# A change to a kernel

A Trainium2 kernel in raw Bass. Each change is traced through the code before it is run; then its result is given, and at the end why.

## The inputs

From the reference program:

~~~python
kernel_name = 'mk_gnn_resnorm_d4_gnn_r8_476dd4'
~~~

The reference program's inputs, by name, type and shape:

~~~text
x: float32 [12500, 32]
src: int32 [400000]
dst: int32 [400000]
edge_attr_2: float32 [400000, 2]
edge_attr_32: float32 [400000, 32]
edge_type_4: int32 [400000]
L0_gnn_W1: float32 [32, 64]
L0_gnn_b1: float32 [64]
L0_gnn_W2: float32 [64, 32]
L0_gnn_b2: float32 [32]
L0_gnn_Wg: float32 [32, 32]
L0_gnn_bg: float32 [32]
L1_gnn_weight: float32 [9, 32, 32]
L1_gnn_root_w: float32 [32, 32]
L1_gnn_root_b: float32 [32]
L2_gnn_w1_W: float32 [32, 32]
L2_gnn_w1_b: float32 [32]
L2_gnn_w2_W: float32 [32, 32]
L2_gnn_w2_b: float32 [32]
L2_gnn_a: float32 [1, 32]
L3_gnn_W1: float32 [96, 64]
L3_gnn_b1: float32 [64]
L3_gnn_W2: float32 [64, 32]
L3_gnn_b2: float32 [32]
~~~

## The kernel

This version passes the check below. Parts that the changes do not touch are left out, as marked.

~~~python
from contextlib import ExitStack
import concourse.bass as bass
from concourse import mybir
F32 = mybir.dt.float32
I32 = mybir.dt.int32
BF16 = mybir.dt.bfloat16
ALU = mybir.AluOpType
ACT = mybir.ActivationFunctionType
AX = mybir.AxisListType
N, E, D, H = 12500, 400000, 32, 64
P = 128
EPP = E // P
NP, NJ = 125, 100
T = 25
SLOTS = 5
LOOPS = EPP // (T * SLOTS)
T1 = 5
# ... lines 18 to 25 stand in the diff
def repeat(eng, count):
    def build(body):
        body(0)
        with eng.Fori(1, count) as i:
            body(i)
    return build
def wait(eng, sem, value):
    if not isinstance(value, int) or value > 0:
        eng.wait_ge(sem, value)
class Chain:
    def __init__(self, eng, sem):
        self.eng, self.sem, self.n, self.base = eng, sem, 0, None
# ... lines 38 to 44 left out
        self.n, self.per = 0, per_iteration
# ... lines 46 to 49 left out
class Pools:
    live = []
    def __init__(self, nc, stack, tag):
        self.nc, self.stack, self.tag = nc, stack, tag
    def sb(self, name, shape, dt=F32):
        return self.stack.enter_context(self.nc.sbuf_tensor(f"{self.tag}_{name}", shape, dt))
    def ps(self, name, shape):
        return self.stack.enter_context(self.nc.psum_tensor(f"{self.tag}_{name}", shape, F32))
    def sem(self, name):
        self.live.append(self.nc.alloc_semaphore(name=f"{self.tag}_{name}"))
        return self.live[-1]
    def sems(self, name, n=SLOTS):
        return [self.sem(f"{name}{k}") for k in range(n)]
# ... lines 63 to 66 left out
def by_partition(ap, parts=P):
    return ap.rearrange("(p t) f -> p t f", p=parts)
def spread(ap, shape):
    return ap.to_broadcast(shape)
def stage_indices(act, src, idx, idx_ready, gathered, tiles, loops):
    @repeat(act, loops)
    def _(i):
        for b in range(SLOTS):
            wait(act, gathered[b], i * (16 * tiles))
            act.activation(idx[:, b, :], src[:, bass.ds(i * (SLOTS * tiles) + b * tiles, tiles)],
                           ACT.Copy).then_inc(idx_ready[b], 1)
# ... lines 78 to 92 left out
def store_running(sp, running, run_rows, scanned, stored, loops):
    @repeat(sp, loops)
    def _(i):
        for b in range(SLOTS):
            wait(sp, scanned[b], i + 1)
            sp.dma_start(run_rows[:, bass.ds(i * (SLOTS * T) + b * T, T), :], running[:, b]).then_inc(stored[b], 16)
# ... lines 99 to 207 stand in the diff
        m = Pools(nc, stack, f"carry{g.phase}")
        g.phase += 1
        ps = m.ps("ps", [P, 4, 512])
        tail_t, state = m.sb("tail_t", [r, P]), m.sb("state", [r, P + 1])
        head = m.sb("head", [P, w])
        tail_max, max_t = m.sb("tail_max", [P, r]), m.sb("max_t", [r, P])
        max_state, drift = m.sb("max_state", [r, P + 1]), m.sb("drift", [r, 2, P])
# ... lines 215 to 222 stand in the diff
            def _(pe):
                if soft:
                    pe.wait_ge(prepared, 1)
                    pe.transpose(ps[0:r, 1, 0:P], tail_max[:, :], g.ident[:, :])
                pe.transpose(ps[0:r, 0, 0:P], tail[:, 0:r], g.ident[:, :]).then_inc(turned, 1)
# ... lines 228 to 230 left out
                pe.transpose(ps[:, 2, 0:r], state[:, 0:P], g.ident[0:r, 0:r]).then_inc(back, 1)
            @block.scalar
            def _(act):
                if soft:
                    act.wait_ge(exp_in, 1)
                    act.activation(drift[:, :, :], drift[:, :, :], ACT.Exp).then_inc(exp_out, 1)
                    act.wait_ge(exp_in, 2)
                    act.activation(fade[:, :], fade[:, :], ACT.Exp).then_inc(exp_out, 1)
            @block.vector
            def _(dve):
# ... lines 241 to 271 left out
                else:
# ... lines 273 to 278 left out
                    dve.scalar_tensor_tensor(head[:, 0:r], ps[:, 2, 0:r], fade[:, 1:2], head[:, 0:r],
                                             ALU.mult, ALU.add).then_inc(head_ok, 1)
            @block.gpsimd
            def _(pool):
                rows = run_dram[0:E + P, 0:w]
                pool.indirect_dma_start(head[:, :], None, rows, bass.IndirectOffsetOnAxis(
                    ap=g.head_idx[:, 0:1], axis=0)).then_inc(head_in, 16)
                pool.wait_ge(head_ok, 1)
# ... lines 287 to 296 stand in the diff
    chain(dve.tensor_scalar(scratch[:, :], scratch[:, :], MAGIC, None, ALU.add))
    chain(dve.tensor_scalar(scratch[:, :], scratch[:, :], -MAGIC, None, ALU.add))
    chain(dve.tensor_copy(high[:, :], scratch[:, :]))
    chain(dve.scalar_tensor_tensor(low[:, :], scratch[:, :], -float(NJ), ids, ALU.mult, ALU.add))
def mark(dve, hot, b, steps, high, low, at):
# ... lines 302 to 305 left out
def count(pe, counts, hot, b):
    for t in range(T):
        last = pe.matmul(counts, hot[:, b, 0:NP, t], hot[:, b, NP:NP + NJ, t], start=False, stop=False,
                         skip_group_check=True)
    return last
def prepare(nc, g, a):
    with ExitStack() as stack:
# ... lines 313 to 315 left out
        nothing = m.sb("nothing", [P, NP], BF16)
# ... lines 317 to 320 left out
        stage, turned, hid = m.sb("stage", [NP, GJ * D]), m.sb("turned", [P, NP]), m.sb("hid", [H + 1, GJ * NP])
        counts = m.ps("counts", [NP, 512])
        turn_ps, hid_ps, h0_ps, small_ps = (m.ps(n, [P, 512]) for n in ("turn_ps", "hid_ps", "h0_ps", "small_ps"))
# ... lines 324 to 456 left out
                def _(i):
                    for b in range(SLOTS):
                        k, n = b % 2, b // 2
                        wait(dve, used[k], i * (3 - k) + n if n else i * (3 - k))
                        mark(dve, hot, k, g.steps, g.high, g.low, i * (SLOTS * T) + b * T).then_inc(marked[k], 1)
# ... lines 462 to 466 left out
                dve.tensor_scalar(g.norm_src[:, :], counts[:, 0:NJ], 1.0, None, ALU.add).then_inc(s["root_in"], 1)
# ... lines 468 to 474 left out
        sent = m.sem("sent")
        with nc.Block() as block:
            @block.sync
            def _(sp):
                for dram, rows in pairs:
                    sp.dma_start(by_partition(dram, NP), rows).then_inc(sent, 16)
                sp.wait_ge(sent, 16 * len(pairs))
def gcn_edges(nc, g):
    with ExitStack() as stack:
        m = Pools(nc, stack, "gcn")
        idx = m.sb("idx", [P, SLOTS, T], I32)
        rows, running = m.sb("rows", [P, SLOTS, T, D]), m.sb("running", [P, SLOTS, T, D])
        hot, nothing = m.sb("hot", [P, 2, NP + NJ, T], BF16), m.sb("nothing", [P, NP], BF16)
# ... lines 488 to 490 left out
        prepared, counted, zeroed, link, ends_in = (m.sem(n) for n in ("prepared", "counted", "zeroed", "link", "ends_in"))
# ... lines 492 to 498 left out
        with nc.Block() as block:
            @block.scalar
            def _(act):
                stage_indices(act, g.src, idx, idx_ready, gathered, T, LOOPS)
            @block.gpsimd
            def _(pool):
                pool.memset(below[:, :], 1.0).then_inc(below_ok, 1)
                pool.wait_ge(below_ok, 1)
                pool.affine_select(out=below[:, :], in_=below[:, :], compare_op=ALU.is_gt, fill=0.0,
                                   base=0, pattern=[[1, NP]], channel_multiplier=-1).then_inc(below_ok, 1)
                gather_rows(pool, g.table[:, 0:D], rows, idx, idx_ready, scanned, gathered, T, LOOPS)
# ... lines 510 to 515 left out
                def _(i):
                    for b in range(SLOTS):
                        sp.dma_start(fill[:, bass.ds(i * (SLOTS * T * D) + b * T * D, T * D)],
                                     zero_slot[:, :]).then_inc(zeroed, 16)
                        wait(sp, scanned[b], i + 1)
                        sp.dma_start(run_rows[:, bass.ds(i * (SLOTS * T) + b * T, T), :],
                                     running[:, b]).then_inc(stored[b], 16)
# ... lines 523 to 530 left out
                def _(i):
                    for b in range(SLOTS):
                        k, n = b % 2, b // 2
                        wait(pe, marked[k], i * (3 - k) + n + 1)
                        count(pe, counts[:, 0:NJ], hot, k).then_inc(used[k], 1)
# ... lines 536 to 544 left out
            def _(dve):
# ... lines 546 to 607 left out
                chain(dve.tensor_scalar(work[:, :], work[:, :], float(E), None, ALU.add))
                chain(dve.tensor_tensor(cum[:, :], cum[:, :], g.deg[:, :], ALU.subtract))
                chain(dve.tensor_tensor(cum[:, :], cum[:, :], work[:, :], ALU.subtract))
                chain(dve.tensor_tensor(cum[:, :], cum[:, :], g.mask[:, :], ALU.mult))
# ... lines 612 to 657 stand in the diff
        idx = m.sb("idx", [P, SLOTS, T1], I32)
        rows = m.sb("rows", [P, SLOTS, T1, K1 * D])
# ... lines 660 to 662 left out
        place = m.sb("place", [P, EPP + T, 2])
        coef = m.sb("coef", [P, T, 2, 3])
        placed, link, scanned, stored, based, halved = (
            m.sem(n) for n in ("placed", "link", "scanned", "stored", "based", "halved"))
        idx_ready, gathered, slot_free = (m.sems(n) for n in ("idx_ready", "gathered", "slot_free"))
        with nc.Block() as block:
# ... lines 669 to 686 left out
            def _(pool):
                gather_rows(pool, g.spline_rows, rows, idx, idx_ready, slot_free, gathered, T1, LOOPS1)
# ... lines 689 to 694 left out
                def _(i):
                    wait(sp, scanned, i + 1)
                    sp.dma_start(run_rows[:, bass.ds(i * T, T), :], running[:, 0]).then_inc(stored, 16)
                sp.wait_ge(stored, 16 * LOOPS1)
            @block.vector
            def _(dve):
# ... lines 701 to 715 left out
                def _(i):
# ... lines 717 to 734 left out
                    for f in range(D):
                        last = dve.tensor_tensor_scan(
                            running[:, 0, :, f], g.keep[:, bass.ds(i * T, T)], msg[:, :, f],
                            running[:, 1, T - 1, f:f + 1], ALU.mult, ALU.add)
                    last.then_inc(scanned, 1)
                    wait(dve, scanned, i + 1)
                    chain(dve.tensor_copy(running[:, 1, T - 1, :], running[:, 0, T - 1, :]))
# ... lines 742 to 773 stand in the diff
        idx = m.sb("idx", [P, SLOTS, T], I32)
        rows, running = m.sb("rows", [P, SLOTS, T, D + 1]), m.sb("running", [P, SLOTS, T, D + 2])
        top, drift, weighted = m.sb("top", [P, T + 1]), m.sb("drift", [P, 2, T]), m.sb("weighted", [P, T, D + 1])
        score = m.sb("score", [P, T])
        idx_ready, gathered, scanned, stored = (m.sems(n) for n in ("idx_ready", "gathered", "scanned", "stored"))
        link, exp_in, exp_out = m.sem("link"), m.sem("exp_in"), m.sem("exp_out")
        with nc.Block() as block:
# ... lines 781 to 785 left out
                def _(i):
                    for b in range(SLOTS):
                        wait(act, gathered[b], (i + 1) * (16 * T))
                        stage_ahead(act, g, idx, idx_ready, T, i + 1, b)
                        wait(act, exp_in, i * SLOTS + b + 1)
                        act.activation(drift[:, :, :], drift[:, :, :], ACT.Exp).then_inc(exp_out, 1)
            @block.gpsimd
            def _(pool):
                gather_rows(pool, g.att_rows, rows, idx, idx_ready, scanned, gathered, T, LOOPS)
            @block.sync
            def _(sp):
                store_running(sp, running, by_partition(g.run[0:E, 0:D + 2]), scanned, stored, LOOPS)
                finish_stores(sp, stored, LOOPS)
            @block.vector
            def _(dve):
# ... lines 801 to 805 left out
                def _(i):
                    chain.loop(i, 8 * SLOTS)
                    for b in range(SLOTS):
                        at = i * (SLOTS * T) + b * T
                        before = (b - 1) % SLOTS
# ... lines 811 to 824 left out
                        wait(dve, scanned[before], i + 1 if b else i)
                        chain(dve.tensor_copy(running[:, b, :, D + 1], top[:, 1:T + 1]))
                        for f in range(D + 1):
                            last = dve.tensor_tensor_scan(
                                running[:, b, :, f], drift[:, 0, :], weighted[:, :, f],
                                running[:, before, T - 1, f:f + 1], ALU.mult, ALU.add)
                        last.then_inc(scanned[b], 1)
                        wait(dve, scanned[b], i + 1)
# ... lines 833 to 887 stand in the diff
    GROUPS = SLOTS * PER
    with ExitStack() as stack:
        m = Pools(nc, stack, "edge_mlp")
        idx = m.sb("idx", [P, SLOTS, T], I32)
        rows = m.sb("rows", [P, SLOTS, T, H])
# ... lines 893 to 899 left out
        (started, turned, turned_sb, product, summed, hid_turned, hid_turned_sb, valued, value_sb, first) = (
            m.sem(n) for n in ("started turned turned_sb product summed hid_turned hid_turned_sb valued value_sb "
                               "first").split())
        with nc.Block() as block:
            @block.sync
            def _(sp):
                places = by_partition(g.fill_rows[0:E, :])
                attrs = by_partition(a["edge_attr_32"])
                run_rows = by_partition(g.run[0:E, 0:D])
# ... lines 909 to 914 left out
                def _(i):
                    for b in range(SLOTS):
                        wait(sp, scanned[b], i + 1)
                        sp.dma_start(run_rows[:, bass.ds(i * (SLOTS * T) + b * T, T), :],
                                     running[:, b]).then_inc(stored[b], 16)
                        load(i, b, (i + 1) * (SLOTS * T) + b * T)
# ... lines 921 to 926 left out
            def _(pool):
                pool.indirect_dma_start(x_dst[:, SLOTS - 1, T - 1, :], None, g.table[:, 0:D],
                                        bass.IndirectOffsetOnAxis(ap=g.first_dst[:, 0:1], axis=0)).then_inc(first, 16)
                gather_rows(pool, g.mlp_rows, rows, idx, idx_ready, scanned, gathered, T, LOOPS)
# ... lines 931 to 1020 left out
            def _(dve):
# ... lines 1022 to 1025 left out
                def _(i):
# ... lines 1027 to 1045 left out
                    def maximum(b):
                        at, before = i * (SLOTS * T) + b * T, (b - 1) % SLOTS
# ... lines 1048 to 1050 left out
                        for f in range(D):
                            last = dve.tensor_tensor_scan(
                                running[:, b, :, f], g.pen[:, bass.ds(at, T)], value[:, b % 2, :, f],
                                running[:, before, T - 1, f:f + 1], ALU.add, ALU.max)
                        last.then_inc(scanned[b], 1)
                    spread_rows(0)
                    for s in range(GROUPS + 5):
                        if s % PER == 0 and s // PER + 1 < SLOTS:
                            spread_rows(s // PER + 1)
                        if 0 <= s - 1 < GROUPS:
                            add_source(s - 1)
                        if 0 <= s - 5 < GROUPS and (s - 5) % PER == PER - 1:
                            maximum((s - 5) // PER)
# ... lines 1064 to 1089 stand in the diff
    g = Globals()
    g.phase = 0
    Pools.live.clear()
    with ExitStack() as stack:
# ... lines 1094 to 1096 left out
        g.ident = m.sb("ident", [P, P])
        g.x = m.sb("x", [NP, NJ, D])
        g.rooted = m.sb("rooted", [NP, NJ, D])
        g.end_idx, g.start_idx, g.node_id = (m.sb(n, [NP, NJ], I32) for n in ("end_idx", "start_idx", "node_id"))
        g.mask, g.pen_node, g.deg = (m.sb(n, [NP, NJ]) for n in ("mask", "pen_node", "deg"))
        g.norm_src = m.sb("norm_src", [NP, NJ])
        g.stat = m.sb("stat", [NP, 2, NJ])
        g.head_idx, g.first_dst, g.iota_e = (m.sb(n, [P, 1], I32) for n in ("head_idx", "first_dst", "iota_e"))
        g.keep_row, g.pen_row = m.sb("keep_row", [D + 2, P]), m.sb("pen_row", [D + 2, P])
        g.tail = m.sb("tail", [P, D + 2])
        g.zeros = m.sb("zeros", [P, D + 2])
        g.score_w = m.sb("score_w", [P, D])
        g.bias = m.sb("bias", [P, 6, H])
        g.wg, g.w_s, g.w_a = (m.sb(n, [P, GJ, D]) for n in ("wg", "w_s", "w_a"))
        g.w_p, g.w_d, g.w_e = (m.sb(n, [P, GJ, H]) for n in ("w_p", "w_d", "w_e"))
        g.w_v = m.sb("w_v", [P, 2, D])
        g.w_y = m.sb("w_y", [P, GJ, (K1 + 1) * D])
        dram = lambda name, shape: nc.dram_tensor(name, shape, F32, kind="Internal").ap()
        g.table = dram("node_rows", (N, D))
        g.spline_rows = dram("spline_rows", (N, K1 * D))
        g.att_rows = dram("att_rows", (N, D + 1))
        g.mlp_rows = dram("mlp_rows", (N, H))
        g.fill_rows = dram("fill_rows", (E + N, D))
# ... lines 1120 to 1122 left out
            g.h0 = f.sb("h0", [NP, NJ, D])
# ... lines 1124 to 1152 left out
        sent = Pools(nc, stack, "spare").sem("sent")
        with nc.Block() as block:
            @block.sync
            def _(sp):
                sp.dma_start(g.run[E:E + P, :], g.zeros[:, 0:D]).then_inc(sent, 16)
                sp.wait_ge(sent, 16)
# ... lines 1159 to 1175 left out
~~~

## The check

Each version is built for the chip and then run in the instruction-level simulator with its race detector on. The run must end, and the outputs must be finite and agree with the reference within bounds. A version can fail by a data race, a semaphore race, a deadlock, NaN or inf, wrong values, a read of memory that it has not written, or a refusal by the build. The simulator fills memory that was never written with NaN and refuses most reads of bytes that still belong to an earlier tile.

## Change 1, to the kernel above

~~~diff
--- before.py
+++ after.py
@@ -18,8 +18,9 @@
 LOOPS1 = EPP // (T1 * SLOTS)
 K1 = 9
 GJ = 4
-UNROLL = 5
-NLOOPS = NJ // (GJ * UNROLL)
+CHUNKS = 5
+CJ = NJ // CHUNKS
+GROUPS = CJ // GJ
 BIG = 1e38
 MAGIC = 12582912.0
 EPS = 1e-5
@@ -99,109 +100,208 @@
 def finish_stores(sp, stored, loops):
     for b in range(SLOTS):
         sp.wait_ge(stored[b], 16 * loops)
-def layer_norm(dve, act, chain, x, tmp, stat, sem_var, sem_std):
-    wide = [NP, NJ, D]
-    chain(dve.tensor_reduce(stat[:, 0, :], x[:, :, :], AX.X, ALU.add))
-    chain(dve.tensor_scalar(stat[:, 0, :], stat[:, 0, :], 1.0 / D, None, ALU.mult))
-    chain(dve.tensor_tensor(x[:, :, :], x[:, :, :], spread(stat[:, 0, :, None], wide), ALU.subtract))
-    chain(dve.tensor_tensor(tmp[:, :, :], x[:, :, :], x[:, :, :], ALU.mult))
-    chain(dve.tensor_reduce(stat[:, 1, :], tmp[:, :, :], AX.X, ALU.add))
-    dve.tensor_scalar(stat[:, 1, :], stat[:, 1, :], 1.0 / D, EPS, ALU.mult, ALU.add).then_inc(sem_var, 1)
-    dve.wait_ge(sem_std, 1)
-    chain(dve.reciprocal(stat[:, 1, :], stat[:, 1, :]))
-    chain(dve.tensor_tensor(x[:, :, :], x[:, :, :], spread(stat[:, 1, :, None], wide), ALU.mult))
-def norm_root(act, stat, sem_var, sem_std):
-    act.wait_ge(sem_var, 1)
-    act.activation(stat[:, 1, :], stat[:, 1, :], ACT.Sqrt).then_inc(sem_std, 1)
-def node_linear(nc, tag, ident, terms, width, sink, table=None):
+def layer_norm(dve, chain, g, cols, tmp, var_ok, std_ok, n, done):
+    wide = [NP, CJ, D]
+    x, mean, var = g.x[:, cols, :], g.stat[:, 0, cols], g.stat[:, 1, cols]
+    chain(dve.tensor_reduce(mean, x, AX.X, ALU.add))
+    chain(dve.tensor_scalar(mean, mean, 1.0 / D, None, ALU.mult))
+    chain(dve.tensor_tensor(x, x, spread(g.stat[:, 0, cols, None], wide), ALU.subtract))
+    chain(dve.tensor_tensor(tmp[:, cols, 0:D], x, x, ALU.mult))
+    chain(dve.tensor_reduce(var, tmp[:, cols, 0:D], AX.X, ALU.add))
+    dve.tensor_scalar(var, var, 1.0 / D, EPS, ALU.mult, ALU.add).then_inc(var_ok, 1)
+    dve.wait_ge(std_ok, n + 1)
+    chain(dve.reciprocal(var, var))
+    dve.tensor_tensor(x, x, spread(g.stat[:, 1, cols, None], wide), ALU.mult).then_inc(done, 1)
+class Linear:
+    def __init__(self, terms, width):
+        self.terms, self.width, self.wide = terms, width, width * GJ > 512
+def node_phase(nc, g, tag, run_rows, rows, before, linear, take, after, finish=None, table=None, sends=(),
+               root_first=None, place=None):
     with ExitStack() as stack:
         m = Pools(nc, stack, tag)
-        nt = len(terms)
-        bank = 512
-        stage = m.sb("stage", [NP, 2, nt, GJ * D])
-        turned = m.sb("turned", [P, 2, nt, NP])
-        turn_ps = m.ps("turn_ps", [P, 2, bank])
-        out_w = bank if width > 128 else width
-        nslot = 1 if width > 128 else 2
-        out_all = m.ps("out_ps", [NP, nslot, GJ * out_w if width > 128 else bank])
-        out_ps = out_all[:, :, 0:GJ * out_w].rearrange("p s (q w) -> p s q w", q=GJ)
-        staged, turned_ps, turned_sb = m.sem("staged"), m.sem("turned_ps"), m.sem("turned_sb")
-        product, taken, sent = m.sem("product"), m.sem("taken"), m.sems("sent", 2)
-        chain_sem = m.sem("chain")
-        row_stage = m.sb("row_stage", [NP, 2, GJ, table[1]]) if table else None
-        sends = {0: 3, 1: 2}
+        fetched, row_sent = m.sems("fetched", CHUNKS), m.sems("row_sent", 2)
+        (link, made, var_ok, std_ok, normed, finished, staged, turned_ps, turned_sb, product, taken, taken_act,
+         sent, root_in, root, placed) = (m.sem(n) for n in (
+             "link made var_ok std_ok normed finished staged turned_ps turned_sb product taken taken_act "
+             "sent root_in root placed").split())
+        kinds = [k for k in (linear, table and table[0]) if k]
+        nt = max([len(k.terms) for k in kinds], default=1)
+        if kinds:
+            stage, turned = m.sb("stage", [NP, 2, nt, GJ * D]), m.sb("turned", [P, 2, nt, NP])
+            turn_ps, small_ps = m.ps("turn_ps", [P, 2, 512]), m.ps("small_ps", [NP, 2, 512])
+        if table:
+            row_stage = m.sb("row_stage", [NP, 2, GJ, table[1].shape[1]])
+        if table and table[0].wide:
+            wide_ps = m.ps("wide_ps", [NP, GJ, 512])
+        jobs = [(c, k, u) for c in range(CHUNKS) for k in kinds for u in range(GROUPS)]
+        def batch(c, kind):
+            return [n for n, (c_, k, _) in enumerate(jobs) if c_ == c and k is kind]
+        def cols_of(n):
+            c, _, u = jobs[n]
+            return slice(c * CJ + u * GJ, c * CJ + (u + 1) * GJ)
+        def before_of(n, wide):
+            return sum(1 for _, k, _ in jobs[:n] if k.wide == wide)
+        def result(n):
+            k = jobs[n][1]
+            if k.wide:
+                return wide_ps[:, :, 0:k.width]
+            return small_ps[:, before_of(n, False) % 2, 0:GJ * k.width].rearrange("p (q w) -> p q w", q=GJ)
+        def table_number(n):
+            return sum(1 for _, k, _ in jobs[:n] if table and k is table[0])
         with nc.Block() as block:
+            @block.gpsimd
+            def _(pool):
+                for c in range(CHUNKS):
+                    for j in range(c * CJ, (c + 1) * CJ):
+                        pool.indirect_dma_start(rows[:, j, :], None, run_rows, bass.IndirectOffsetOnAxis(
+                            ap=g.end_idx[:, j:j + 1], axis=0)).then_inc(fetched[c], 16)
+                if place is not None:
+                    for c in range(CHUNKS):
+                        pool.wait_ge(normed, c + 1)
+                        for j in range(c * CJ, (c + 1) * CJ):
+                            pool.indirect_dma_start(
+                                place, bass.IndirectOffsetOnAxis(ap=g.start_idx[:, j:j + 1], axis=0),
+                                g.x[:, j, :], None).then_inc(placed, 16)
+                    pool.wait_ge(placed, 16 * NJ)
             @block.scalar
             def _(act):
-                @repeat(act, NLOOPS)
-                def _(i):
-                    def put(b):
-                        if b >= 2:
-                            wait(act, turned_ps, i * UNROLL + b - 1)
-                        else:
-                            wait(act, turned_ps, i * UNROLL)
-                        for k, (rows, _) in enumerate(terms):
-                            last = act.activation(
-                                stage[:, b % 2, k, :].rearrange("p (j f) -> p j f", f=D),
-                                rows[:, bass.ds(i * (GJ * UNROLL) + b * GJ, GJ), :], ACT.Copy)
-                        last.then_inc(staged, 1)
-                    put(0)
-                    for b in range(UNROLL):
-                        if b + 1 < UNROLL:
-                            put(b + 1)
-                        wait(act, turned_ps, i * UNROLL + b + 1)
-                        wait(act, product, i * UNROLL + max(b - 1, 0))
-                        act.activation(
-                            turned[:, b % 2, :, :],
-                            turn_ps[:, b % 2, 0:nt * NP].rearrange("p (k n) -> p k n", n=NP),
-                            ACT.Copy).then_inc(turned_sb, 1)
+                if root_first:
+                    act.wait_ge(root_in, 1)
+                    act.activation(root_first, root_first, ACT.Sqrt).then_inc(root, 1)
+                def put(n):
+                    act.wait_ge(turned_ps, n - 1) if n > 1 else None
+                    for k, (tile, _) in enumerate(jobs[n][1].terms):
+                        last = act.activation(stage[:, n % 2, k, :].rearrange("p (j f) -> p j f", f=D),
+                                              tile[:, cols_of(n), :], ACT.Copy)
+                    last.then_inc(staged, 1)
+                def take_wide(n):
+                    act.wait_ge(product, n + 1)
+                    b = table_number(n)
+                    if b >= 2:
+                        act.wait_ge(row_sent[b % 2], 16 * (b // 2))
+                    act.activation(row_stage[:, b % 2, 2:4, :], wide_ps[:, 2:4, 0:K1 * D], ACT.Copy)
+                    act.activation(g.rooted[:, cols_of(n), :], wide_ps[:, :, K1 * D:K1 * D + D],
+                                   ACT.Copy).then_inc(taken_act, 1)
+                def turn_rows(c, kind):
+                    ns = batch(c, kind)
+                    put(ns[0])
+                    for n in ns:
+                        if n + 1 in ns:
+                            put(n + 1)
+                        act.wait_ge(turned_ps, n + 1)
+                        act.wait_ge(product, n - 1) if n > 1 else None
+                        k = len(kind.terms)
+                        act.activation(turned[:, n % 2, 0:k, :],
+                                       turn_ps[:, n % 2, 0:k * NP].rearrange("p (k n) -> p k n", n=NP),
+                                       ACT.Copy).then_inc(turned_sb, 1)
+                        if kind.wide and n > ns[0]:
+                            take_wide(n - 1)
+                    if kind.wide:
+                        take_wide(ns[-1])
+                for c in range(CHUNKS):
+                    if linear:
+                        act.wait_ge(made, c + 1)
+                        turn_rows(c, linear)
+                    act.wait_ge(var_ok, c + 1)
+                    cols = slice(c * CJ, (c + 1) * CJ)
+                    act.activation(g.stat[:, 1, cols], g.stat[:, 1, cols], ACT.Sqrt).then_inc(std_ok, 1)
+                    if table:
+                        act.wait_ge(normed, c + 1)
+                        turn_rows(c, table[0])
             @block.tensor
             def _(pe):
-                @repeat(pe, NLOOPS)
-                def _(i):
-                    def turn(b):
-                        wait(pe, staged, i * UNROLL + b + 1)
-                        wait(pe, turned_sb, i * UNROLL + max(b - 1, 0))
-                        for k in range(nt):
-                            last = pe.transpose(turn_ps[:, b % 2, k * NP:(k + 1) * NP], stage[:, b % 2, k, :],
-                                                ident[0:NP, 0:NP])
-                        last.then_inc(turned_ps, 1)
-                    turn(0)
-                    for b in range(UNROLL):
-                        if b + 1 < UNROLL:
-                            turn(b + 1)
-                        wait(pe, turned_sb, i * UNROLL + b + 1)
-                        wait(pe, taken, i * UNROLL + (b if nslot == 1 else max(b - 1, 0)))
-                        per = 1 if width > 128 else GJ
-                        for q in range(0, GJ, per):
-                            for k, (_, w) in enumerate(terms):
-                                last = pe.matmul(out_ps[:, b % nslot, q:q + per, 0:width], turned[:, b % 2, k, :],
-                                                 w[:, q:q + per, :], start=(k == 0), stop=(k == nt - 1))
-                        last.then_inc(product, 1)
+                def turn(n):
+                    pe.wait_ge(staged, n + 1)
+                    pe.wait_ge(turned_sb, n - 1) if n > 1 else None
+                    for k in range(len(jobs[n][1].terms)):
+                        last = pe.transpose(turn_ps[:, n % 2, k * NP:(k + 1) * NP], stage[:, n % 2, k, :],
+                                            g.ident[0:NP, 0:NP])
+                    last.then_inc(turned_ps, 1)
+                for c in range(CHUNKS):
+                    for kind in kinds:
+                        ns = batch(c, kind)
+                        turn(ns[0])
+                        for n in ns:
+                            if n + 1 in ns:
+                                turn(n + 1)
+                            pe.wait_ge(turned_sb, n + 1)
+                            b = before_of(n, kind.wide)
+                            last_term = len(kind.terms) - 1
+                            if kind.wide:
+                                if b:
+                                    pe.wait_ge(taken, n)
+                                    pe.wait_ge(taken_act, b)
+                                for q in range(GJ):
+                                    lanes = slice(D * q, D * q + D)
+                                    for k, (_, w) in enumerate(kind.terms):
+                                        last = pe.matmul(wide_ps[:, q, 0:kind.width], turned[lanes, n % 2, k, :],
+                                                         w[lanes, q, :], start=(k == 0), stop=(k == last_term))
+                            else:
+                                if b >= 2:
+                                    pe.wait_ge(taken, n - 1)
+                                for k, (_, w) in enumerate(kind.terms):
+                                    last = pe.matmul(result(n), turned[:, n % 2, k, :], w[:, :, :],
+                                                     start=(k == 0), stop=(k == last_term))
+                            last.then_inc(product, 1)
             @block.vector
             def _(dve):
-                @repeat(dve, NLOOPS)
-                def _(i):
-                    for b in range(UNROLL):
-                        wait(dve, product, i * UNROLL + b + 1)
-                        if table:
-                            n = len([c for c in range(b) if c % 2 == b % 2])
-                            wait(dve, sent[b % 2], (i * sends[b % 2] + n) * 16)
-                        sink(dve, out_ps[:, b % nslot, :, 0:width], i * (GJ * UNROLL) + b * GJ,
-                             row_stage[:, b % 2] if table else None).then_inc(taken, 1)
-            if table:
-                @block.sync
-                def _(sp):
-                    rows = by_partition(table[0], NP)
-                    @repeat(sp, NLOOPS)
-                    def _(i):
-                        for b in range(UNROLL):
-                            wait(sp, taken, i * UNROLL + b + 1)
-                            sp.dma_start(rows[:, bass.ds(i * (GJ * UNROLL) + b * GJ, GJ), :],
-                                         row_stage[:, b % 2]).then_inc(sent[b % 2], 16)
-                    for s in range(2):
-                        sp.wait_ge(sent[s], 16 * NLOOPS * sends[s])
-def carry(nc, g, kind, run_dram, tail, node_rows):
+                chain = Chain(dve, link)
+                if root_first:
+                    dve.tensor_scalar(root_first, g.deg[:, :], 1.0, None, ALU.add).then_inc(root_in, 1)
+                    dve.wait_ge(root, 1)
+                    chain(dve.reciprocal(root_first, root_first))
+                def tables(c):
+                    for n in batch(c, table[0]):
+                        dve.wait_ge(product, n + 1)
+                        b = table_number(n)
+                        if b >= 2:
+                            dve.wait_ge(row_sent[b % 2], 16 * (b // 2))
+                        if table[0].wide:
+                            last = dve.tensor_copy(row_stage[:, b % 2, 0:2, :], wide_ps[:, 0:2, 0:K1 * D])
+                        else:
+                            last = dve.tensor_tensor(row_stage[:, b % 2], result(n),
+                                                     spread(table[2], [NP, GJ, table[0].width]), ALU.add)
+                        last.then_inc(taken, 1)
+                for c in range(CHUNKS):
+                    cols = slice(c * CJ, (c + 1) * CJ)
+                    dve.wait_ge(fetched[c], 16 * CJ)
+                    before(dve, chain, cols, made)
+                    if table and c:
+                        tables(c - 1)
+                    if linear:
+                        for n in batch(c, linear):
+                            dve.wait_ge(product, n + 1)
+                            take(dve, result(n), cols_of(n)).then_inc(taken, 1)
+                        dve.wait_ge(taken, batch(c, linear)[-1] + 1)
+                    after(dve, chain, cols)
+                    layer_norm(dve, chain, g, cols, rows, var_ok, std_ok, c, normed)
+                    if finish:
+                        dve.wait_ge(normed, c + 1)
+                        finish(dve, chain, cols).then_inc(finished, 1)
+                if table:
+                    tables(CHUNKS - 1)
+            @block.sync
+            def _(sp):
+                for c in range(CHUNKS):
+                    cols = slice(c * CJ, (c + 1) * CJ)
+                    sp.wait_ge(finished if finish else normed, c + 1)
+                    for dram, tile in sends:
+                        sp.dma_start(by_partition(dram, NP)[:, cols, :], tile[:, cols, :]).then_inc(sent, 16)
+                    if table:
+                        for n in batch(c, table[0]):
+                            sp.wait_ge(taken, n + 1)
+                            if table[0].wide:
+                                sp.wait_ge(taken_act, table_number(n) + 1)
+                            b = table_number(n)
+                            sp.dma_start(by_partition(table[1], NP)[:, cols_of(n), :],
+                                         row_stage[:, b % 2]).then_inc(row_sent[b % 2], 16)
+                if sends:
+                    sp.wait_ge(sent, 16 * CHUNKS * len(sends))
+                if table:
+                    total = CHUNKS * GROUPS
+                    sp.wait_ge(row_sent[0], 16 * ((total + 1) // 2))
+                    sp.wait_ge(row_sent[1], 16 * (total // 2))
+def carry(nc, g, kind, run_dram, tail):
     w = {"sum": D, "max": D, "softmax": D + 2}[kind]
     r = {"sum": D, "max": D, "softmax": D + 1}[kind]
     with ExitStack() as stack:
@@ -215,8 +315,8 @@
         new_max, fade = m.sb("new_max", [P, 1]), m.sb("fade", [P, 2])
         turned, scanned, back, exp_in, exp_out = (
             m.sem(x) for x in ("turned", "scanned", "back", "exp_in", "exp_out"))
-        prepared, head_in, head_ok, head_out, fetched, link = (
-            m.sem(x) for x in ("prepared", "head_in", "head_ok", "head_out", "fetched", "link"))
+        prepared, head_in, head_ok, head_out, link = (
+            m.sem(x) for x in ("prepared", "head_in", "head_ok", "head_out", "link"))
         soft = kind == "softmax"
         with nc.Block() as block:
             @block.tensor
@@ -287,10 +387,6 @@
                 pool.indirect_dma_start(rows, bass.IndirectOffsetOnAxis(ap=g.head_idx[:, 0:1], axis=0),
                                         head[:, :], None).then_inc(head_out, 16)
                 pool.wait_ge(head_out, 16)
-                for j in range(NJ):
-                    pool.indirect_dma_start(node_rows[:, j, :], None, rows, bass.IndirectOffsetOnAxis(
-                        ap=g.end_idx[:, j:j + 1], axis=0)).then_inc(fetched, 16)
-                pool.wait_ge(fetched, 16 * NJ)
 def digits(dve, chain, ids, high, low, scratch):
     chain(dve.tensor_scalar(scratch[:, :], ids, 0.5, 1.0 / NJ, ALU.add, ALU.mult))
     chain(dve.tensor_scalar(scratch[:, :], scratch[:, :], -0.5, None, ALU.add))
@@ -612,46 +708,24 @@
                 chain(dve.tensor_tensor(cum[:, :], cum[:, :], work[:, :], ALU.add))
                 chain(dve.tensor_copy(g.start_idx[:, :], cum[:, :]))
 def gcn_nodes(nc, g):
-    wide = [NP, NJ, D]
     with ExitStack() as stack:
         m = Pools(nc, stack, "gcn_n")
-        agg, out = m.sb("agg", wide), m.sb("out", wide)
-        carry(nc, g, "sum", g.run, g.tail, agg)
-        link, root_in, root = m.sem("link"), m.sem("root_in"), m.sem("root")
-        with nc.Block() as block:
-            @block.vector
-            def _(dve):
-                chain = Chain(dve, link)
-                dve.tensor_scalar(g.stat[:, 0, :], g.deg[:, :], 1.0, None, ALU.add).then_inc(root_in, 1)
-                chain(dve.tensor_tensor(agg[:, :, :], agg[:, :, :], spread(g.mask[:, :, None], wide), ALU.mult))
-                chain(dve.tensor_tensor(agg[:, :, :], agg[:, :, :], g.m0[:, :, :], ALU.add))
-                dve.wait_ge(root, 1)
-                chain(dve.reciprocal(g.stat[:, 0, :], g.stat[:, 0, :]))
-                chain(dve.tensor_tensor(agg[:, :, :], agg[:, :, :], spread(g.stat[:, 0, :, None], wide), ALU.mult))
-            @block.scalar
-            def _(act):
-                act.wait_ge(root_in, 1)
-                act.activation(g.stat[:, 0, :], g.stat[:, 0, :], ACT.Sqrt).then_inc(root, 1)
-        def to_out(dve, ps, at, _):
-            return dve.tensor_tensor(out[:, bass.ds(at, GJ), :], ps, spread(g.bias[0:NP, 0:1, 0:D], [NP, GJ, D]), ALU.add)
-        node_linear(nc, "gcn_lin", g.ident, [(agg, g.wg)], D, to_out)
-        link2, var, std = m.sem("link2"), m.sem("var"), m.sem("std")
-        with nc.Block() as block:
-            @block.vector
-            def _(dve):
-                chain = Chain(dve, link2)
-                chain(dve.scalar_tensor_tensor(out[:, :, :], out[:, :, :], 0.0, g.h0[:, :, :], ALU.max, ALU.add))
-                chain(dve.tensor_tensor(g.x[:, :, :], g.x[:, :, :], out[:, :, :], ALU.add))
-                layer_norm(dve, None, chain, g.x, agg, g.stat, var, std)
-            @block.scalar
-            def _(act):
-                norm_root(act, g.stat, var, std)
-    spline_table(nc, g)
-def spline_table(nc, g):
-    def to_table(dve, ps, at, rows):
-        dve.tensor_copy(rows, ps[:, :, 0:K1 * D])
-        return dve.tensor_copy(g.rooted[:, bass.ds(at, GJ), :], ps[:, :, K1 * D:K1 * D + D])
-    node_linear(nc, "spl_tab", g.ident, [(g.x, g.w_y)], (K1 + 1) * D, to_table, (g.spline_rows, K1 * D))
+        agg, out = m.sb("agg", [NP, NJ, D]), m.sb("out", [NP, NJ, D])
+        norm_dst = m.sb("norm_dst", [NP, NJ])
+        wide = [NP, CJ, D]
+        carry(nc, g, "sum", g.run, g.tail)
+        def before(dve, chain, cols, made):
+            chain(dve.tensor_tensor(agg[:, cols, :], agg[:, cols, :], spread(g.mask[:, cols, None], wide), ALU.mult))
+            chain(dve.tensor_tensor(agg[:, cols, :], agg[:, cols, :], g.m0[:, cols, :], ALU.add))
+            dve.tensor_tensor(agg[:, cols, :], agg[:, cols, :], spread(norm_dst[:, cols, None], wide),
+                              ALU.mult).then_inc(made, 1)
+        def take(dve, ps, cols):
+            return dve.tensor_tensor(out[:, cols, :], ps, spread(g.bias[0:NP, 0:1, 0:D], [NP, GJ, D]), ALU.add)
+        def after(dve, chain, cols):
+            chain(dve.scalar_tensor_tensor(out[:, cols, :], out[:, cols, :], 0.0, g.h0[:, cols, :], ALU.max, ALU.add))
+            chain(dve.tensor_tensor(g.x[:, cols, :], g.x[:, cols, :], out[:, cols, :], ALU.add))
+        node_phase(nc, g, "gcn_node", g.run[0:E + P, 0:D], agg, before, Linear([(agg, g.wg)], D), take, after,
+                   table=(Linear([(g.x, g.w_y)], (K1 + 1) * D), g.spline_rows, None), root_first=norm_dst[:, :])
 def spline_edges(nc, g, a):
     with ExitStack() as stack:
         m = Pools(nc, stack, "spln")
@@ -742,32 +816,27 @@
                 chain.end_loop(LOOPS1)
                 chain(dve.tensor_copy(g.tail[:, 0:D], running[:, 1, T - 1, :]))
 def spline_nodes(nc, g):
-    wide = [NP, NJ, D]
     with ExitStack() as stack:
         m = Pools(nc, stack, "spl_n")
-        agg = m.sb("agg", wide)
-        carry(nc, g, "sum", g.run, g.tail, agg)
-        link, var, std = m.sem("link"), m.sem("var"), m.sem("std")
-        table = m.sb("table", [NP, NJ, D + 1])
-        with nc.Block() as block:
-            @block.vector
-            def _(dve):
-                chain = Chain(dve, link)
-                chain(dve.tensor_scalar(g.stat[:, 0, :], g.deg[:, :], 1.0, None, ALU.max))
-                chain(dve.reciprocal(g.stat[:, 0, :], g.stat[:, 0, :]))
-                chain(dve.tensor_tensor(g.stat[:, 0, :], g.stat[:, 0, :], g.mask[:, :], ALU.mult))
-                chain(dve.tensor_tensor(agg[:, :, :], agg[:, :, :], spread(g.stat[:, 0, :, None], wide), ALU.mult))
-                chain(dve.tensor_tensor(agg[:, :, :], agg[:, :, :], g.rooted[:, :, :], ALU.add))
-                chain(dve.tensor_tensor(agg[:, :, :], agg[:, :, :], spread(g.bias[0:NP, 1:2, 0:D], wide), ALU.add))
-                chain(dve.tensor_tensor(g.x[:, :, :], g.x[:, :, :], agg[:, :, :], ALU.add))
-                layer_norm(dve, None, chain, g.x, agg, g.stat, var, std)
-                chain(dve.tensor_copy(table[:, :, 0:D], g.x[:, :, :]))
-                chain(dve.tensor_tensor(agg[:, :, :], g.x[:, :, :], spread(g.score_w[0:NP, None, :], wide), ALU.mult))
-                chain(dve.tensor_reduce(table[:, :, D:D + 1], agg[:, :, :], AX.X, ALU.add))
-            @block.scalar
-            def _(act):
-                norm_root(act, g.stat, var, std)
-        write_rows(nc, "att_tab", [(g.att_rows, table[:, :, :])])
+        agg, table = m.sb("agg", [NP, NJ, D]), m.sb("table", [NP, NJ, D + 1])
+        mean = m.sb("mean", [NP, NJ])
+        wide = [NP, CJ, D]
+        carry(nc, g, "sum", g.run, g.tail)
+        def before(dve, chain, cols, made):
+            chain(dve.tensor_scalar(mean[:, cols], g.deg[:, cols], 1.0, None, ALU.max))
+            chain(dve.reciprocal(mean[:, cols], mean[:, cols]))
+            chain(dve.tensor_tensor(mean[:, cols], mean[:, cols], g.mask[:, cols], ALU.mult))
+            chain(dve.tensor_tensor(agg[:, cols, :], agg[:, cols, :], spread(mean[:, cols, None], wide), ALU.mult))
+        def after(dve, chain, cols):
+            chain(dve.tensor_tensor(agg[:, cols, :], agg[:, cols, :], g.rooted[:, cols, :], ALU.add))
+            chain(dve.tensor_tensor(agg[:, cols, :], agg[:, cols, :], spread(g.bias[0:NP, 1:2, 0:D], wide), ALU.add))
+            chain(dve.tensor_tensor(g.x[:, cols, :], g.x[:, cols, :], agg[:, cols, :], ALU.add))
+        def finish(dve, chain, cols):
+            chain(dve.tensor_copy(table[:, cols, 0:D], g.x[:, cols, :]))
+            chain(dve.tensor_tensor(agg[:, cols, :], g.x[:, cols, :], spread(g.score_w[0:NP, None, :], wide), ALU.mult))
+            return dve.tensor_reduce(table[:, cols, D:D + 1], agg[:, cols, :], AX.X, ALU.add)
+        node_phase(nc, g, "spl_node", g.run[0:E + P, 0:D], agg, before, None, None, after, finish,
+                   sends=[(g.att_rows, table)])
 def attention_edges(nc, g):
     with ExitStack() as stack:
         m = Pools(nc, stack, "attn")
@@ -833,55 +902,29 @@
                 chain.end_loop(LOOPS)
                 chain(dve.tensor_copy(g.tail[:, :], running[:, SLOTS - 1, T - 1, :]))
 def attention_nodes(nc, g):
-    wide = [NP, NJ, D]
     with ExitStack() as stack:
         m = Pools(nc, stack, "att_n")
-        state, agg, out = m.sb("state", [NP, NJ, D + 2]), m.sb("agg", wide), m.sb("out", wide)
-        carry(nc, g, "softmax", g.run, g.tail, state)
-        link, link2, var, std = (m.sem(n) for n in ("link", "link2", "var", "std"))
-        with nc.Block() as block:
-            @block.vector
-            def _(dve):
-                chain = Chain(dve, link)
-                chain(dve.tensor_tensor(g.stat[:, 0, :], state[:, :, D], g.mask[:, :], ALU.mult))
-                chain(dve.scalar_tensor_tensor(g.stat[:, 0, :], g.stat[:, 0, :], 1.0, g.mask[:, :],
-                                               ALU.add, ALU.subtract))
-                chain(dve.reciprocal(g.stat[:, 0, :], g.stat[:, 0, :]))
-                chain(dve.tensor_tensor(g.stat[:, 0, :], g.stat[:, 0, :], g.mask[:, :], ALU.mult))
-                chain(dve.tensor_tensor(agg[:, :, :], state[:, :, 0:D], spread(g.stat[:, 0, :, None], wide), ALU.mult))
-        def to_out(dve, ps, at, _):
-            return dve.tensor_tensor(out[:, bass.ds(at, GJ), :], ps, spread(g.bias[0:NP, 2:3, 0:D], [NP, GJ, D]), ALU.add)
-        node_linear(nc, "att_lin", g.ident, [(agg, g.w_a), (g.x, g.w_s)], D, to_out)
-        with nc.Block() as block:
-            @block.vector
-            def _(dve):
-                chain = Chain(dve, link2)
-                chain(dve.tensor_tensor(agg[:, :, :], spread(g.mask[:, :, None], wide),
-                                        spread(g.bias[0:NP, 3:4, 0:D], wide), ALU.mult))
-                chain(dve.tensor_tensor(out[:, :, :], out[:, :, :], agg[:, :, :], ALU.add))
-                chain(dve.tensor_tensor(g.x[:, :, :], g.x[:, :, :], out[:, :, :], ALU.add))
-                layer_norm(dve, None, chain, g.x, agg, g.stat, var, std)
-            @block.scalar
-            def _(act):
-                norm_root(act, g.stat, var, std)
-    def to_table(dve, ps, at, rows):
-        return dve.tensor_tensor(rows, ps, spread(g.bias[0:NP, 5:6, 0:H], [NP, GJ, H]), ALU.add)
-    node_linear(nc, "mlp_tab", g.ident, [(g.x, g.w_p)], H, to_table, (g.mlp_rows, H))
-    with ExitStack() as stack:
-        m = Pools(nc, stack, "mlp_spread")
-        placed, sent = m.sem("placed"), m.sem("sent")
-        with nc.Block() as block:
-            @block.gpsimd
-            def _(pool):
-                for j in range(NJ):
-                    pool.indirect_dma_start(
-                        g.fill_rows, bass.IndirectOffsetOnAxis(ap=g.start_idx[:, j:j + 1], axis=0),
-                        g.x[:, j, :], None).then_inc(placed, 16)
-                pool.wait_ge(placed, 16 * NJ)
-            @block.sync
-            def _(sp):
-                sp.dma_start(by_partition(g.table[:, 0:D], NP), g.x[:, :, :]).then_inc(sent, 16)
-                sp.wait_ge(sent, 16)
+        state, agg, out = m.sb("state", [NP, NJ, D + 2]), m.sb("agg", [NP, NJ, D]), m.sb("out", [NP, NJ, D])
+        share = m.sb("share", [NP, NJ])
+        wide = [NP, CJ, D]
+        carry(nc, g, "softmax", g.run, g.tail)
+        def before(dve, chain, cols, made):
+            chain(dve.tensor_tensor(share[:, cols], state[:, cols, D], g.mask[:, cols], ALU.mult))
+            chain(dve.scalar_tensor_tensor(share[:, cols], share[:, cols], 1.0, g.mask[:, cols], ALU.add, ALU.subtract))
+            chain(dve.reciprocal(share[:, cols], share[:, cols]))
+            chain(dve.tensor_tensor(share[:, cols], share[:, cols], g.mask[:, cols], ALU.mult))
+            dve.tensor_tensor(agg[:, cols, :], state[:, cols, 0:D], spread(share[:, cols, None], wide),
+                              ALU.mult).then_inc(made, 1)
+        def take(dve, ps, cols):
+            return dve.tensor_tensor(out[:, cols, :], ps, spread(g.bias[0:NP, 2:3, 0:D], [NP, GJ, D]), ALU.add)
+        def after(dve, chain, cols):
+            chain(dve.tensor_tensor(agg[:, cols, :], spread(g.mask[:, cols, None], wide),
+                                    spread(g.bias[0:NP, 3:4, 0:D], wide), ALU.mult))
+            chain(dve.tensor_tensor(out[:, cols, :], out[:, cols, :], agg[:, cols, :], ALU.add))
+            chain(dve.tensor_tensor(g.x[:, cols, :], g.x[:, cols, :], out[:, cols, :], ALU.add))
+        node_phase(nc, g, "att_node", g.run[0:E + P, 0:D + 2], state, before, Linear([(agg, g.w_a), (g.x, g.w_s)], D),
+                   take, after, table=(Linear([(g.x, g.w_p)], H), g.mlp_rows, g.bias[0:NP, 5:6, 0:H]),
+                   sends=[(g.table, g.x)], place=g.fill_rows)
 def mlp_edges(nc, g, a):
     GE = 5
     PER = T // GE
@@ -1064,26 +1107,19 @@
                 dve.wait_ge(scanned[SLOTS - 1], LOOPS)
                 dve.tensor_copy(g.tail[:, 0:D], running[:, SLOTS - 1, T - 1, :])
 def mlp_nodes(nc, g, out):
-    wide = [NP, NJ, D]
     with ExitStack() as stack:
         m = Pools(nc, stack, "mlp_n")
-        top = m.sb("top", wide)
-        carry(nc, g, "max", g.run, g.tail, top)
-        link, var, std = m.sem("link"), m.sem("var"), m.sem("std")
-        with nc.Block() as block:
-            @block.vector
-            def _(dve):
-                chain = Chain(dve, link)
-                chain(dve.tensor_tensor(top[:, :, :], top[:, :, :], spread(g.mask[:, :, None], wide), ALU.mult))
-                chain(dve.tensor_tensor(top[:, :, :], top[:, :, :], spread(g.pen_node[:, :, None], wide), ALU.add))
-                chain(dve.tensor_tensor(top[:, :, :], top[:, :, :], spread(g.bias[0:NP, 4:5, 0:D], wide), ALU.add))
-                chain(dve.tensor_tensor(top[:, :, :], top[:, :, :], g.x[:, :, :], ALU.max))
-                chain(dve.tensor_tensor(g.x[:, :, :], g.x[:, :, :], top[:, :, :], ALU.add))
-                layer_norm(dve, None, chain, g.x, top, g.stat, var, std)
-            @block.scalar
-            def _(act):
-                norm_root(act, g.stat, var, std)
-        write_rows(nc, "result", [(out, g.x[:, :, :])])
+        top = m.sb("top", [NP, NJ, D])
+        wide = [NP, CJ, D]
+        carry(nc, g, "max", g.run, g.tail)
+        def before(dve, chain, cols, made):
+            chain(dve.tensor_tensor(top[:, cols, :], top[:, cols, :], spread(g.mask[:, cols, None], wide), ALU.mult))
+            chain(dve.tensor_tensor(top[:, cols, :], top[:, cols, :], spread(g.pen_node[:, cols, None], wide), ALU.add))
+            chain(dve.tensor_tensor(top[:, cols, :], top[:, cols, :], spread(g.bias[0:NP, 4:5, 0:D], wide), ALU.add))
+        def after(dve, chain, cols):
+            chain(dve.tensor_tensor(top[:, cols, :], top[:, cols, :], g.x[:, cols, :], ALU.max))
+            chain(dve.tensor_tensor(g.x[:, cols, :], g.x[:, cols, :], top[:, cols, :], ALU.add))
+        node_phase(nc, g, "mlp_node", g.run[0:E + P, 0:D], top, before, None, None, after, sends=[(out, g.x)])
 class Globals:
     pass
 def graph_layers(nc, a, out, stop=99):
~~~

### Trace

1. Hunks in order.
 - Constants: `UNROLL`, `NLOOPS` go. `CHUNKS=5`, `CJ=20`, `GROUPS=5` come.
 - `layer_norm` works on 20 columns of `g.x` and `g.stat`, with `var_ok`, `std_ok`, `normed`.
 - `node_linear` becomes `node_phase`: `stage`, `turned`, `row_stage`, `turn_ps`, `small_ps`, `wide_ps`, 23 semaphores, code for five engines.
 - `carry` loses `fetched` and the 100 gathers.
 - `gcn_nodes`, `spline_nodes`, `attention_nodes`, `mlp_nodes` supply callbacks. New tiles are `norm_dst`, `mean`, `share`.
 - The scatter to `g.fill_rows` and the store of `g.table` move into the attention phase.

2. Gathers. `carry` still ends its pool stream with `pool.wait_ge(head_out, 16)` and leaves its block before `node_phase` opens one. Chunk c receives 20 gathers on `fetched[c]`, and DVE waits `16 * CJ` = 320, the full total. No partial count over shared DMAs is used. Sources match the old `rows`: 32 columns of `g.run`, or 34 for softmax. The removed wait on `fetched` is replaced by all five DVE waits.

3. Job numbering for GCN: linear 0-4, table 5-9, linear 10-14, table 15-19, up to 49. Does DVE increment `taken` in that order? It takes linear 0, then in chunk 1 calls `tables(0)` before linear 1, and ends with `tables(4)`. The order is job order, so `taken >= n` means jobs 0..n-1.

4. `stage` and `turn_ps` slots. `put(n)` waits `turned_ps >= n-1`, which covers job n-2. `turn(n)` waits `turned_sb >= n-1`, which covers the ACT read of job n-2's bank. The write of `turned` waits `product >= n-1`. For n=10, the first of a new batch, these are 9, 9 and 9, covering job 8. For n=0 and 1 both slots are fresh. The last, n=49, waits on 48. All close.

5. `small_ps`. In GCN, n=10 is small number 5 in slot 1, whose last owner is job 3; `taken >= 9` covers it. n=12 is number 7, whose last owner is number 5, job 10; `taken >= 11` covers it. In attention every job is small, so the owner is n-2 and `taken >= n-1` is exact. PE writes one bank while DVE reads the other.

6. `wide_ps`. n=5 has b=0 and fresh banks. n=6 waits `taken >= 6` and `taken_act >= 1`. n=15 waits `taken >= 15` and `taken_act >= 5`, so both readers of job 9 are done. n=49 waits 49 and 24. Each q occupies one 2 KiB bank.

7. Can these waits lock? At n=6 PE needs job 5 taken by DVE, which sits in `tables(0)` after `before(1)`. That needs only `fetched[1]` and earlier DVE work. ACT takes job 5 after turning job 6, and PE issued `turn(6)` before job 5's products. Then `product >= 6` releases `take_wide(5)`. Job 7, table number 2, needs `row_sent[0] >= 16`. SP sends number 0 after `taken >= 6` and `taken_act >= 1`, having passed `normed >= 1`. The send lies behind no dependent wait. In chunk 1, `made` rises before `tables(0)`, so ACT passes `made >= 2` once table batch 0 is finished. No cycle appears. For attention, n=7 needs `taken >= 6`, which `tables(0)` supplies. The last chunk drains through `tables(CHUNKS - 1)`.

8. `row_stage`. Number b waits `16 * (b // 2)` on its parity semaphore. b=24 waits 192, twelve sends of even numbers 0..22. The final waits are 16*13 and 16*12, and 13+12=25. DVE writes q 0:2 and ACT q 2:4 in disjoint bytes; SP waits for both counts.

9. Wide matmul operands. `turned[lanes, ...]` and `w[lanes, q, :]` both start at 0, 32, 64 or 96, the row tile starts that the Trainium skill allows. Different row tiles of one tiling mode must not write one PSUM bank and quadrant at once; here q selects both row tile and bank, so they are distinct. Width is 320, below 512. Rows 32q..32q+31 of the transposed stage are the features of node q. The old product used all 128 rows for every q and gave per-node results, so the weight rows outside the lane block had to be zero. Values agree.

10. Is one PSUM bank read by two engines at once? DVE runs `tensor_copy(row_stage[:, b % 2, 0:2, :], wide_ps[:, 0:2, 0:K1 * D])`. ACT first copies banks 2:4, then reads `wide_ps[:, :, K1 * D:K1 * D + D]`, which includes banks 0 and 1. Both are released by the same `product`, and nothing orders them against each other. The Trainium skill's PSUM page says that even two readers in one bank and quadrant collide on silicon. The bytes are disjoint (0:288 against 288:320) and neither is a write, so values cannot be disturbed by ordering. ACT's leading 576-element copy staggers the reads, but no semaphore guarantees it. Whether the check counts a read pair as a bank conflict is not shown. This stays open as the main risk.

11. PSUM size: `turn_ps` 2, `small_ps` 2 and `wide_ps` 4 banks make exactly 8 in GCN. `carry`'s four banks leave with its stack. This fits if no bank is held globally; no printed global tile uses `ps`.

12. SBUF. GCN nodes hold `agg` and `out` at 12800 B each, `row_stage` 9216 B and about 2.5 KB more. The edge phase held `rows` and `running` at 16000 B each plus `hot` at 22500 B. Growth is small.

13. Norm and reuse. `tmp` overwrites `rows[:, cols, 0:D]`. In GCN ACT read `agg[:, cols]` before `staged`, and DVE waited `taken` for the chunk's last job, so the read is finished. In attention `state` was read before `made`, and `g.x` is updated in `after` only once chunk c's linear results are taken. The variance chain runs through `var_ok`, `std_ok >= n+1`, a chained reciprocal, then `normed`. `finish` waits `normed`, so its same-engine read is ordered.

14. First writers. `norm_dst` is written from `g.deg + 1`, passes Sqrt under `root_in`/`root`, then a chained reciprocal, before `before` reads it. `mean` and `share` are written inside `before`, chained. `g.rooted` is filled by ACT for all 25 groups before the spline phase.

15. Stores and scatter. SP reads `g.x` or `table` after `normed` or `finished` reaches c+1; those columns are not rewritten in the phase. The pool scatter waits likewise and ends on 1600. `sent` is awaited only at its full total of 80.

16. Semaphores: 23 per phase against fewer before. Whether `Pools.live` is recycled lies in left-out lines, as do any other uses of `UNROLL`. Neither can be judged here.

17. Weighing. Every write-read, read-write and slot reuse closes by a counted wait, and no deadlock was found. The riskiest write reuse is `wide_ps`, closed by `pe.wait_ge(taken, n)` together with `pe.wait_ge(taken_act, b)`. The one open place is the pair of reads in banks 0 and 1, which would be a bank conflict if reads count. With no write involved and disjoint bytes, a pass is forecast, with B as the main alternative.

Verdict before the run: it passes the check (chance of passing: 62 in 100).

### Result

The version failed with a data race.

~~~text
PsumBankConflict: PSUM bank conflict (core 0): DVE READ(gcn_node_wide_ps) and the earlier Activation READ(gcn_node_wide_ps) both use PSUM bank 4, partitions 0-31, and nothing orders them: the earlier instruction is Activation instruction #294 and engine DVE is only synchronized with Activation instructions through #290.
Prior Instruction I-2884 : ACT Activation out=[dt.float32@g_rooted_set:[[3200, 125], [1, 128]]] in=[dt.float32@gcn_node_wide_ps_set+288:[[2048, 125], [512, 4], [1, 32]], 0, 1, 0] func=ActivationFunctionType.Copy  update:S[gcn_node_taken_act]++1
Current Instruction I-3654 : DVE TensorCopy wait:S[gcn_node_product]>=6 out=[dt.float32@gcn_node_row_stage_set:[[2304, 125], [1, 576]]] in=[dt.float32@gcn_node_wide_ps_set:[[2048, 125], [512, 2], [1, 288]]]  update:S[gcn_node_taken]++1
~~~

## Trying a fix

Step 10 found it: bank 4 is `wide_ps` q 0, read by DVE's 288-column `TensorCopy` under `product >= 6` and by Activation #294 at offset 288. A repair can give each engine whole banks: DVE q 0:2, ACT q 2:4, `g.rooted` included.

~~~diff
--- before.py
+++ after.py
@@ -181,5 +181,6 @@
                         act.wait_ge(row_sent[b % 2], 16 * (b // 2))
                     act.activation(row_stage[:, b % 2, 2:4, :], wide_ps[:, 2:4, 0:K1 * D], ACT.Copy)
-                    act.activation(g.rooted[:, cols_of(n), :], wide_ps[:, :, K1 * D:K1 * D + D],
+                    at = cols_of(n).start
+                    act.activation(g.rooted[:, at + 2:at + 4, :], wide_ps[:, 2:4, K1 * D:K1 * D + D],
                                    ACT.Copy).then_inc(taken_act, 1)
                 def turn_rows(c, kind):
@@ -258,5 +259,7 @@
                             dve.wait_ge(row_sent[b % 2], 16 * (b // 2))
                         if table[0].wide:
-                            last = dve.tensor_copy(row_stage[:, b % 2, 0:2, :], wide_ps[:, 0:2, 0:K1 * D])
+                            at = cols_of(n).start
+                            dve.tensor_copy(row_stage[:, b % 2, 0:2, :], wide_ps[:, 0:2, 0:K1 * D])
+                            last = dve.tensor_copy(g.rooted[:, at:at + 2, :], wide_ps[:, 0:2, K1 * D:K1 * D + D])
                         else:
                             last = dve.tensor_tensor(row_stage[:, b % 2], result(n),
~~~

DVE now reads only banks of q 0 and 1, ACT only those of q 2 and 3, so no bank has two readers. Four columns of `g.rooted` are still filled per job, two by each engine. `taken` and `taken_act` keep their counts, each raised by the engine's second copy, and PE still waits for both before job n+1 writes. The main risk is a later fault that the first stop hid, since four phases had not finished. Chance of passing: 85 in 100.

The patched version passed the check.

The run confirms that the check accepts the split by whole banks and that no second fault was hidden behind the first; the patched version was not run on a chip. The patch cures the fault and adds no wait, so both engines still evacuate each wide job together. It gives up ACT's copy of two of the four `g.rooted` columns, which DVE now makes. The two hunks ran only together. No other printed place needs mending.

## Why change 1 failed

The deciding rule is on the Trainium skill's PSUM page: two different engines may not access one bank and quadrant at the same time, reads against reads included, whichever columns they touch. Before the change, `to_table` made both copies on DVE, so no second engine read the product.

A chip would be harmed if the reads overlap: the page reports ScalarE-read with VectorE-read raising `PSUM_COLLISION`, mostly with wrong data. This kernel on a chip: not run.

The trace in hindsight. Step 10 found the exact pair, saw that nothing orders it, and cited the two-reader rule. It then said that "neither is a write, so values cannot be disturbed by ordering". That is false by the same page, which reports colliding readers getting wrong data. The printed check indeed does not say whether it counts a read pair, but the page's rule does, so an unordered pair in one bank was a fault to forecast and no ground for a pass. The 576-element copy that "staggers the reads" orders nothing, since DVE may start at any time after `product`.

Step 17 turned this into a pass on the same false ground and named `wide_ps` as the riskiest write reuse. That reuse does close through `taken` and `taken_act`, but those waits order PE after the readers, not one reader against the other. The two waits on `product` and the slices `0:2` and `:` showed the fault before the run. The counts in steps 4 to 8 hold, and the patched version keeps them. Step 16's "fewer before" is false for two of the phases: with `fetched`, the old GCN and attention node code also allocated 23 semaphores each, eight of them in each `node_linear`. This had no part in the failure.

To carry over. When evacuation of a PSUM tile is split between ScalarE and VectorE, list the banks each instruction reads and require disjoint banks (or quadrants) or a wait between the two engines. Disjoint columns of one bank, and both accesses being reads, are no protection.
